# A change to a kernel

A Trainium2 kernel in raw Bass. Each change is traced through the code before it is run; then its result is given, and at the end why.

## The inputs

The reference program's inputs, by name, type and shape:

~~~text
L0_attn_hidden_states: float32 [2, 512, 512]
L0_attn_Wq: float32 [512, 4096]
L0_attn_bq: float32 [4096]
L0_attn_Wk: float32 [512, 4096]
L0_attn_bk: float32 [4096]
L0_attn_Wv: float32 [512, 4096]
L0_attn_bv: float32 [4096]
L0_attn_Wo: float32 [4096, 512]
L0_attn_bo: float32 [512]
L0_attn_gq: float32 [4096]
L0_attn_gk: float32 [4096]
L0_ffn_W_base: float32 [512, 512]
L0_ffn_b_base: float32 [512]
L0_ffn_W_gate: float32 [8, 512]
L0_ffn_W_thr: float32 [1, 512]
L0_ffn_b_thr: float32 [1]
L0_ffn_A: float32 [8, 16, 512]
L0_ffn_B: float32 [8, 512, 16]
~~~

## The kernel

This version passes the check below. Parts that the changes do not touch are left out, as marked.

~~~python
from contextlib import ExitStack
import concourse.bass as bass
from concourse import mybir
F32 = mybir.dt.float32
F32R = mybir.dt.float32r
F16 = mybir.dt.float16
ALU = mybir.AluOpType
ACT = mybir.ActivationFunctionType
AX = mybir.AxisListType
P = 128
def build(nc, x, w_qk, w_vo, tables, bo, w_base, w_in, b_t, b_base, b_thr, out):
    NT = x.shape[0]
    D = x.shape[2]
    C = D // P
    HEADS = w_qk.shape[0]
    INNER = HEADS * P
    PAIRS = HEADS // 2
    TB = NT // 2
    S = TB * P
    TOK = NT * P
    E = 8
# ... lines 22 to 33 stand in the diff
            return stack.enter_context(nc.sbuf_tensor(name, shape, dt))
        def sem(name):
            return ctx.enter_context(nc.semaphore(name))
        ps = ctx.enter_context(nc.psum_tensor("ps", [P, 8, 512], F32))
        SCORE, YB, VB, OB = 0, 4, 6, 7
        X_UP, W_UP, QK_UP, P_UP = 2.0 ** 10, 2.0 ** 14, 2.0 ** 9, 2.0 ** 14
# ... lines 40 to 45 stand in the diff
        SUMS = (5, 5, 7, 1)
        Z = ((4, 5, 6, 7), (7, 6, 7, 6))
        HIDDEN = (2, 2)
        BASE = ((0, 1, 4, 5), (7, 6, 0, 1))
        HW = (3, 4)
        LAST = (1, 2)
        y = sb("y", [P, NT, D])
        xh = sb("xh", [P, C, TOK], F16)
        xl = sb("xl", [P, C, TOK], F16)
        ident = sb("ident", [P, P])
        ones = sb("ones", [P, P])
        tab = sb("tab", [P, 5, HEADS])
        wv_stage = sb("wv_stage", [P, C, 2 * P])
# ... lines 59 to 66 stand in the diff
        var_eps = sb("var_eps", [P, 4, NT])
        rstd = sb("rstd", [P, 4, NT])
        nmr = sb("nmr", [P, 4, NT])
# ... lines 70 to 106 left out
        with ExitStack() as a_only:
# ... lines 108 to 111 left out
            acc = sb("acc", [P, 2, TOK], F32, a_only)
            qk_out = sb("qk_out", [P, 2, 2, 2, S], F32, a_only)
            q_s = sb("q_s", [P, 2, TOK], F32, a_only)
            u_stage = sb("u_stage", [P, 2, 2 * D], F32, a_only)
        with ExitStack() as b_only:
            vh = sb("vh", [P, NT, 2 * P], F16, b_only)
# ... lines 118 to 135 stand in the diff
        k_hi = sb("k_hi", [P, 2, S], F16)
        k_lo = sb("k_lo", [P, 2, S], F16)
        rms_row = sb("rms_row", [P, 2, TOK])
        def factors(b):
            return rms_row[:, 0, b * S:(b + 1) * S]
# ... lines 141 to 148 stand in the diff
                return x_first[:, t, :]
            return qk_in[:, 2:4, :, :].rearrange("p a w n -> p (a w) n")[:, t - TB, :]
        hw = rms_row[:, 0, :].rearrange("p (b n) -> p b n", b=2)
        bb = wv_stage[:, 0:2, :].rearrange("p a n -> p (a n)")
        g_e = sb("g_e", [P, NT, E])
# ... lines 154 to 159 stand in the diff
        g_s = tab[:, 0:3, :].rearrange("p a h -> p (a h)")[:, 0:10 * NT].rearrange("p (k t) -> p k t", t=NT)
        x_loaded = [sem(f"x_loaded{t}") for t in range(NT)]
        tab_loaded = sem("tab_loaded")
# ... lines 163 to 190 left out
        wv_lo_ready = sem("wv_lo_ready")
        wo_hi_ready = sem("wo_hi_ready")
        wo_lo_ready = sem("wo_lo_ready")
# ... lines 194 to 225 left out
        q_hi_ready = sem("q_hi_ready")
# ... lines 227 to 259 left out
        in_loaded = sem("in_loaded")
        bt_loaded = sem("bt_loaded")
        wb_loaded = sem("wb_loaded")
        thr_loaded = sem("thr_loaded")
        x_first_loaded = sem("x_first_loaded")
# ... lines 265 to 270 stand in the diff
        x_reloaded = sem("x_reloaded")
        y_shifted = sem("y_shifted")
        x_added = sem("x_added")
# ... lines 274 to 277 left out
        zh_ready = sem("zh_ready")
        zl_ready = sem("zl_ready")
        hidden_ready = sem("hidden_ready")
        gate_in = sem("gate_in")
        gate_exp = sem("gate_exp")
        hw_ready = sem("hw_ready")
        hw_turned = sem("hw_turned")
        hw_hi_ready = sem("hw_hi_ready")
        hw_lo_ready = sem("hw_lo_ready")
# ... lines 287 to 291 left out
        def f32(ap):
            return ap.bitcast(F32)
        block = ctx.enter_context(nc.Block())
        @block.sync
        def _(sp):
# ... lines 297 to 324 left out
            def store_qk(h, par, b, count):
                sp.wait_ge(k_out_ready, count)
                sp.sem_inc(u_begun, 1)
                sp.wait_ge(q_lo_ready, count)
# ... lines 329 to 366 left out
            sp.dma_start(wv_stage[:, :, :].rearrange("p c n -> p (c n)"), w_vo[0]).then_inc(wv_loaded, 16)
            phase_a(2, -1)
            phase_a(2, 0)
            sp.dma_start(wo_stage[:, :, :].rearrange("p h n -> p (h n)"), w_vo[PAIRS]).then_inc(wo_loaded, 16)
# ... lines 371 to 379 left out
            sp.dma_start(tops_v[:, :], vo_top_scratch[0:1].broadcast_to([P, P])).then_inc(v_tops_loaded, 16)
# ... lines 381 to 393 left out
            sp.dma_start(tops_o[:, :], vo_top_scratch[1:2].broadcast_to([P, P])).then_inc(o_tops_loaded, 16)
            sp.wait_ge(wv_lo_ready, 2)
            sp.dma_start(wv_stage[:, :, :].rearrange("p c n -> p (c n)"), w_vo[1]).then_inc(wv_loaded, 16)
            for s in range(2, 4):
                load_qk(0, s)
            def load_wv(p):
                sp.wait_ge(wv_lo_ready, 2 * p + 4)
# ... lines 401 to 404 left out
            def load_wo(p):
                sp.wait_ge(wo_lo_ready, 2 * p + 2)
                sp.dma_start(wo_stage[:, :, :], w_vo[bass.ds(p + PAIRS + 1, 1)].rearrange(
                    "a p (h n) -> p (a h) n", h=2)).then_inc(wo_loaded, 16)
            def step(p, s, first=False, weights=True, more=True):
                n = 4 * p + s
                if more:
                    sp.wait_ge(scores_ready, 4 * n + 4)
                    load_qk(p + 1, s)
                    if s == 1 and not first:
                        load_wo(p)
                    if s == 3 and weights and not first:
                        load_wv(p)
                sp.wait_ge(high_ready, 4 * n + 4)
                sp.sem_inc(turn_begun, 1)
                if not (first and s < 2):
                    sp.wait_ge(o_product, n - 1)
                    sp.sem_inc(turn_begun, 1)
                sp.dma_start_transpose(pair_k[:, s % 2, 0].rearrange("p i k q -> p (i k) q"),
                                       pair_q[:, 0].rearrange("p i k -> p (i k)")).then_inc(high_turned, 16)
                sp.wait_ge(low_ready, 4 * n + 4)
                sp.sem_inc(turn_begun, 1)
                sp.dma_start_transpose(pair_k[:, s % 2, 1].rearrange("p i k q -> p (i k) q"),
                                       pair_q[:, 1].rearrange("p i k -> p (i k)")).then_inc(low_turned, 16)
# ... lines 429 to 433 left out
                    store_last(0)
            load_wv(0)
            for s in range(4):
# ... lines 437 to 442 stand in the diff
            with sp.Fori(2, PAIRS - 2) as p:
                for s in range(4):
# ... lines 445 to 458 stand in the diff
            for t in range(TB):
                sp.dma_start(x_again(t), x[t]).then_inc(x_first_loaded, 16)
            step(PAIRS - 1, 3, more=False)
            sp.wait_ge(scores_ready, 16 * PAIRS)
            for t in range(TB, NT):
                sp.dma_start(x_again(t), x[t]).then_inc(x_reloaded, 16)
            for t, by, count in ((0, 1, 1), (1, 1, 2), (2, 1, 3), (3, 1, 4), (4, 0, 1), (5, 0, 2), (6, 0, 3),
                                 (7, 1, 5)):
                sp.wait_ge(out_ready[by], count)
# ... lines 468 to 470 left out
        def _(pool):
# ... lines 472 to 479 left out
            def inverse_root(dst, src, done):
                roots[0] += 1
                pool.wait_ge(var_ready, roots[0])
                pool.tensor_tensor(dst, src, minus_half[:, 0:src.shape[1]], ALU.pow).then_inc(done, 1)
# ... lines 484 to 489 left out
            def low_q(par, b, count):
                pool.wait_ge(q_hi_ready, count)
                pool.tensor_tensor(pair(qk_out[:, par, b, 1, :])[:, 1, :], q_s[:, par, b * S:(b + 1) * S],
                                   pair(qk_out[:, par, b, 1, :])[:, 0, :], ALU.subtract).then_inc(q_lo_ready, 1)
            def add_batch(h, par, b, sq):
                cols = slice(b * S, (b + 1) * S)
                pool.wait_ge(acc_ready, 4 * h + 6 + 2 * b)
                for w in range(2):
                    pool.wait_ge(sq_ready, sq + w)
                    pool.tensor_tensor(acc[:, w, cols], acc[:, w, cols], squares[:, par, w, cols],
                                       ALU.add).then_inc(acc_ready, 1)
# ... lines 501 to 515 left out
            def split_weights(hi_ready, lo_ready, count, lo, stage, hi, up, done):
                pool.wait_ge(hi_ready, count)
                pool.sem_inc(o_begun, 1)
                pool.tensor_scalar(stage, stage, up, None, ALU.mult).then_inc(w_scaled, 1)
                pool.wait_ge(w_scaled, done)
                pool.tensor_tensor(lo, stage, hi, ALU.subtract).then_inc(lo_ready, 1)
# ... lines 522 to 531 left out
            def add_squares(pos, done):
                par, g = BY_BATCH[pos]
                w, cols = g % 2, slice(g // 2 * S, (g // 2 + 1) * S)
                pool.wait_ge(acc_ready, done)
                pool.wait_ge(sq_ready, 8 * (PAIRS - 1) + pos + 1)
                pool.tensor_tensor(acc[:, w, cols], acc[:, w, cols], squares[:, par, w, cols],
                                   ALU.add).then_inc(acc_ready, 1)
            def rms_roots(b):
                cols = slice(NT * b, NT * b + NT)
# ... lines 541 to 546 left out
            def low_k(s, m):
                pool.wait_ge(qk_hi_ready, m + 1)
                pool.tensor_tensor(k_lo[:, s % 2, :], qk_in[:, s, 0, :], k_hi[:, s % 2, :],
                                   ALU.subtract).then_inc(qk_lo_ready, 1)
# ... lines 551 to 568 left out
            def split_o(s, n):
                sl, b = s % 2, s // 2
                cols = slice(b * S, (b + 1) * S)
                pool.wait_ge(o_t_ready, n + 1)
                pool.sem_inc(o_begun, 1)
                pool.tensor_copy(oth[:, sl, cols], o_t[:, sl, :]).then_inc(oth_ready, 1)
                pool.wait_ge(oth_ready, n + 1)
                pool.tensor_tensor(otl[:, sl, cols], o_t[:, sl, :], oth[:, sl, cols],
                                   ALU.subtract).then_inc(otl_ready, 1)
            def step(p, s, par, prepare=True, weights=True):
                n = 4 * p + s
                split_o((s - 2) % 4, n - 2)
                if prepare:
                    scale_k(p + s // 2, (s + 2) % 4)
                if weights:
                    if s == 0:
                        split_wo(p, par, 1, n - 2)
                    if s == 1:
                        split_wv(p + 1, 1 - par, 0, n - 2)
                    if s == 2:
                        split_wv(p + 1, 1 - par, 2, n - 2)
                    if s == 3:
                        split_wo(p + 1, 1 - par, 0, n - 2)
                if prepare:
                    low_k((s + 2) % 4, n + 2)
# ... lines 594 to 612 left out
                    step(2 * i + 1, s, 1)
            for s in range(4):
                step(PAIRS - 2, s, 0)
# ... lines 616 to 624 stand in the diff
            low_base(2)
# ... lines 626 to 635 stand in the diff
                pool.tensor_tensor(y[:, t, :], y[:, t, :], x_again(t), ALU.add).then_inc(out_ready[0], 1)
            ln_roots(1, 0, TB)
            ln_roots(2, 0, TB)
# ... lines 639 to 649 left out
        def _(act):
            def high_wa(h, slot):
                act.wait_ge(qk_up_ready, h + 1)
                for w in range(2):
                    act.activation(wa_hi[:, slot, w], wa_stage[:, slot, w], ACT.Copy,
                                   scale=qk_up[:, slot, w:w + 1]).then_inc(wa_hi_ready, 1)
            def norm_x(*tiles):
                for t in tiles:
                    act.wait_ge(nmr_ready, t // 2 + 1)
                    act.activation(y[:, t, :], y[:, t, :], ACT.Identity, bias=nmr[:, 0, t:t + 1],
                                   scale=rstd[:, 0, t:t + 1]).then_inc(x_normed[0], 1)
            def high_x(b):
                for t in range(TB * b, TB * b + TB):
                    act.wait_ge(x_turned, t + 1)
                    act.activation(xh[:, :, t * P:(t + 1) * P],
                                   ps[:, X[t], :].rearrange("p (c n) -> p c n", c=C), ACT.Copy,
                                   scale=X_UP).then_inc(xh_ready, 1)
# ... lines 667 to 675 left out
            def bias_columns(h, par):
                act.activation(q_k_bias[:, par, :], tab[:, 0:2, bass.ds(h, 1)].rearrange(
                    "p w a -> p (w a)"), ACT.Copy, scale=X_UP).then_inc(bias_ready, 1)
            def square(par, g, slot, count):
                w, b = g % 2, g // 2
                act.wait_ge(qk_product, count)
                act.activation(squares[:, par, w, b * S:(b + 1) * S], ps[:, 4 * par + g, :],
                               ACT.Square, bias=q_k_bias[:, par, w:w + 1],
                               scale=qk_down[:, slot, w:w + 1]).then_inc(sq_ready, 1)
            def query(par, g, slot):
                b = g // 2
                act.activation(q_s[:, par, b * S:(b + 1) * S], ps[:, 4 * par + g, :], ACT.Identity,
                               bias=q_b[:, slot:slot + 1], scale=Q_DOWN).then_inc(q_s_ready, 1)
                act.activation(pair(qk_out[:, par, b, 1, :])[:, 0, :], ps[:, 4 * par + g, :], ACT.Identity,
                               bias=q_b[:, slot:slot + 1], scale=Q_DOWN).then_inc(q_hi_ready, 1)
# ... lines 691 to 720 left out
            def split_wv(pair, slot, c):
                act.activation(wv_hi[:, slot, c:c + 2, :], wv_stage[:, c:c + 2, :],
                               ACT.Copy, scale=v_up[:, :]).then_inc(wv_hi_ready, 1)
            def split_wo(pair, slot, h):
                act.activation(wo_hi[:, slot, h, :], wo_stage[:, h, :], ACT.Copy,
                               scale=o_up[:, :]).then_inc(wo_hi_ready, 1)
# ... lines 727 to 759 left out
            def evacuate_o(h, s, n):
                act.wait_ge(o_product, n + 1)
                act.sem_inc(o_begun, 1)
                act.activation(o_t[:, s % 2, :], ps[:, OB, :], ACT.Identity, bias=tab[:, 4, bass.ds(h, 1)],
                               scale=O_DOWN).then_inc(o_t_ready, 1)
            def last_high(h):
                bank = (OB, VB)[h]
# ... lines 767 to 781 left out
            def exponentials(n, sl, i):
                act.wait_ge(max_ready, 4 * n + i + 1)
                act.activation(ps[:, SCORE + i, :], ps[:, SCORE + i, :], ACT.Exp, bias=neg_max[:, sl, i:i + 1],
                               scale=-1.0, accum_out=row_sum[:, sl, i:i + 1]).then_inc(exp_ready, 1)
            def high_halves(n, sl, i, first=False):
# ... lines 787 to 790 left out
                act.activation(pair_q[:, 0, i, :], ps[:, SCORE + i, :], ACT.Identity,
                               scale=row_inv[:, sl, i:i + 1]).then_inc(high_ready, 1)
            def output(p, s):
                evacuate_o(2 * p + s % 2 - (0 if s >= 2 else 2), (s - 2) % 4, 4 * p + s - 2)
            def step(p, s, par, weights, value=True, prepare=True):
                n = 4 * p + s
                sl = s % 2
                output(p, s)
                for i in range(TB):
                    exponentials(n, sl, i)
                if prepare:
                    high_k((s + 2) % 4, n + 2)
                for i in range(TB):
                    high_halves(n, sl, i)
                if value:
                    evacuate_v(n + 2, 2 * ((s + 1) % 4), VB)
                weights()
# ... lines 808 to 870 left out
            with act.Fori(1, PAIRS // 2 - 1) as i:
                pair_of_heads(2 * i, 0)
                pair_of_heads(2 * i + 1, 1)
# ... lines 874 to 888 stand in the diff
            def shift(b):
                act.wait_ge(nmr_ready, 5 + 2 * b)
                act.wait_ge(z_ready[1], 2 * b + 2)
# ... lines 892 to 894 left out
            def make_z(b):
                act.wait_ge(nmr_ready, 6 + 2 * b)
                for k in range(0, TB, 2):
# ... lines 898 to 900 left out
                    act.activation(z[:, k, :], y[:, t, :], ACT.Identity, bias=nmr[:, 2, t:t + 1],
                                   scale=rstd[:, 2, t:t + 1]).then_inc(z_ready[0], 1)
            def high_z(b, tiles):
                for t in (TB * b + k for k in tiles):
# ... lines 905 to 920 stand in the diff
                               scale=rstd[:, 3, t:t + 1]).then_inc(ffn_normed, 1)
            step(PAIRS - 1, 3, 1, nothing, value=False, prepare=False)
            squares_left(1, 0)
# ... lines 924 to 944 left out
        def _(pe):
# ... lines 946 to 976 left out
            def q_or_k(par, g, slot):
                w, b = g % 2, g // 2
                cols = slice(b * S, (b + 1) * S)
# ... lines 980 to 1023 left out
            def v_item(slot, tile, bank):
                for k in range(2):
                    cols = slice((tile + k) * P, (tile + k + 1) * P)
# ... lines 1027 to 1059 left out
            def y_item(slot, tile, bank):
                cols = slice(tile * P, (tile + 1) * P)
# ... lines 1062 to 1095 left out
            def step(p, s, par):
                n = 4 * p + s
                pe.wait_ge(qk_lo_ready, n + 1)
                scores(n, s)
                values(p, s, par, n)
                rows(p, s, par, n)
                attend(n - 1, (s - 1) % 2, (s - 1) % 4 // 2)
# ... lines 1103 to 1123 left out
            pe.wait_ge(wv_lo_ready, 4)
# ... lines 1125 to 1156 left out
            pe.wait_ge(wo_lo_ready, 2 * PAIRS)
# ... lines 1158 to 1177 left out
            def last_rows(h):
                for t in range(TB):
                    cols = slice((TB + t) * P, (TB + t + 1) * P)
# ... lines 1181 to 1190 left out
            def turn_z(b, tiles):
                for k in tiles:
                    pe.wait_ge(z_ready[k % 2], 2 * b + k // 2 + 1)
                    for c in range(C):
                        ins = pe.transpose(ps[:, Z[b][k], c * P:(c + 1) * P],
                                           z[:, k, c * P:(c + 1) * P], ident[:, :])
                    ins.then_inc(z_turned, 1)
            def hidden(b, tiles):
                for k in tiles:
# ... lines 1200 to 1210 stand in the diff
                cols = slice((TB * b + k) * P, (TB * b + k + 1) * P)
                for c in parts:
                    three(ps[:, BASE[b][k], :], (zh[:, c, cols], zl[:, c, cols]),
                          (wb_hi[:, c, :], wb_lo[:, c, :]), c == 0, False)
# ... lines 1215 to 1219 left out
            def experts(b, k):
                pe.wait_ge(hw_lo_ready, b + 1)
                cols = slice(k * P, (k + 1) * P)
# ... lines 1223 to 1225 left out
            pe.wait_ge(ffn_lo_ready, 2 + C)
# ... lines 1227 to 1234 left out
            pe.wait_ge(zl_ready, TB + 1)
            turn_z(1, (2,))
            pe.wait_ge(zl_ready, TB + 2)
# ... lines 1238 to 1252 left out
            rows, cols = slice((NT - 1) * P, NT * P), slice((TB - 1) * P, TB * P)
# ... lines 1254 to 1261 left out
        def _(dve):
            links, measured, roots = [0], [0], [0]
            def link(ins):
                links[0] += 1
                ins.then_inc(chain, 1)
                dve.wait_ge(chain, links[0])
            def y_tile(t):
                return y[:, t, :]
            def tile_stats(src, stage, t):
                dve.bn_stats(stats[:, stage, t, :], src(t)).then_inc(stats_ready, 1)
            def tile_moments(stage, t):
                measured[0] += 1
                dve.wait_ge(stats_ready, measured[0])
                dve.bn_aggr(mv[:, stage, t, :], stats[:, stage, t, :]).then_inc(mv_ready, 1)
# ... lines 1276 to 1283 left out
            def variances(stage, t, k):
                tiles = slice(t, t + k)
                dve.wait_ge(mv_ready, measured[0])
                dve.tensor_scalar(var_eps[:, stage, tiles], mv[:, stage, tiles, 1], LN_EPS, None,
                                  ALU.add).then_inc(var_ready, 1)
# ... lines 1289 to 1301 left out
            def with_bias(h):
                if h == 0:
                    dve.wait_ge(tab_loaded, 16)
                    dve.tensor_reduce(b_abs[:, :], tab[:, 0, 0:2].unsqueeze(2), AX.X, ALU.max,
                                      apply_absolute_value=True).then_inc(b_abs_ready, 1)
# ... lines 1307 to 1376 left out
            def scale_tables():
                dve.wait_ge(exp_scale_ready, 3)
                dve.reciprocal(gain_up[:, :], gain_down[:, :]).then_inc(gain_step, 1)
                dve.tensor_reduce(vo_top[:, 0:1], tab[:, 4, :], AX.X, ALU.max,
                                  apply_absolute_value=True).then_inc(gain_step, 1)
# ... lines 1382 to 1395 left out
            def low_x(tiles):
                for t in tiles:
                    dve.wait_ge(xh_ready, t + 1)
                    cols = slice(t * P, (t + 1) * P)
# ... lines 1400 to 1447 left out
            def largest_of_unit(u, slot, count):
                dve.wait_ge(u_loaded[slot], count)
                dve.sem_inc(col_begun, 1)
                dve.tensor_reduce(vo_top[:, bass.ds(u + 1, 1)], u_stage[:, slot, :], AX.X, ALU.max,
                                  apply_absolute_value=True).then_inc(u_top_ready, 1)
# ... lines 1453 to 1528 left out
            def mean_squares(b, bank):
                cols = slice(NT * b, NT * b + NT)
# ... lines 1531 to 1585 left out
            def add_last_y(count, tile, bank):
                dve.wait_ge(y_product, count)
# ... lines 1588 to 1593 left out
            def variances_left(stage, b):
                tiles = slice(TB * b, TB * b + TB)
                dve.wait_ge(left_ready, NT * b + TB * stage)
                dve.tensor_scalar(var_eps[:, stage, tiles], left_sq[:, stage, tiles], 1.0 / D, LN_EPS, ALU.mult,
                                  ALU.add).then_inc(var_ready, 1)
# ... lines 1599 to 1602 left out
            def last_low(h):
                dve.wait_ge(last_high_ready, h + 1)
                dve.tensor_tensor(otl[:, h, S:2 * S], ps[:, (OB, VB)[h], :], oth[:, h, S:2 * S],
                                  ALU.subtract).then_inc(last_low_ready, 1)
# ... lines 1607 to 1613 left out
            def inverses(n, sl):
                dve.wait_ge(exp_ready, 4 * n + 4)
                dve.reciprocal(row_rec[:, sl, :], row_sum[:, sl, :]).then_inc(rec_ready, 1)
# ... lines 1617 to 1619 left out
            def low_halves(n, sl, i, first=False):
# ... lines 1621 to 1623 left out
                dve.scalar_tensor_tensor(out=pair_q[:, 1, i, :], in0=ps[:, SCORE + i, :],
                                         scalar=row_inv[:, sl, i:i + 1],
                                         in1=pair_q[:, 0, i, :], op0=ALU.mult,
                                         op1=ALU.subtract).then_inc(low_ready, 1)
# ... lines 1628 to 1630 left out
            def step(p, s, par, value=True, rows=True, down=True, to=None):
                n = 4 * p + s
                sl = s % 2
                maxima(n, sl)
                if rows:
                    add_rows((s - 1) % 4, n - 1, to)
                inverses(n, sl)
                for i in range(TB):
                    low_halves(n, sl, i)
                if value:
                    split_v(n + 2, 2 * ((s + 1) % 4), VB)
                if down:
                    scores_down(n + 1, 2 * p + (s + 1) % 2 + (2 if s == 3 else 0), 1 - sl, (s + 1) % 4 // 2)
# ... lines 1644 to 1670 left out
            for i in range(TB):
                low_halves(2, 0, i)
            scores_down(3, 1, 1, 1)
# ... lines 1674 to 1688 stand in the diff
                if t < TB:
                    dve.wait_ge(x_first_loaded, 16 * TB)
                else:
                    dve.wait_ge(x_reloaded, 16 * TB)
                dve.scalar_tensor_tensor(out=y[:, t, :], in0=y[:, t, :], scalar=rstd[:, 1, t:t + 1],
                                         in1=x_again(t), op0=ALU.mult, op1=ALU.add,
# ... lines 1695 to 1705 left out
            def make_z(b):
                for k in range(1, TB, 2):
# ... lines 1708 to 1710 left out
                    dve.tensor_scalar(z[:, k, :], y[:, t, :], neg_mean[:, 2, t:t + 1], rstd[:, 2, t:t + 1],
                                      ALU.add, ALU.mult).then_inc(z_ready[1], 1)
            def low_z(k, b):
# ... lines 1714 to 1721 stand in the diff
                return g_s[:, k, TB * b:TB * b + TB].unsqueeze(2).broadcast_to([P, TB, E])
            def gate_arguments(b):
                gb = slice(TB * b, TB * b + TB)
                dve.wait_ge(hidden_ready, b + 1)
                if b == 0:
                    dve.wait_ge(thr_loaded, 16)
# ... lines 1728 to 1735 stand in the diff
                dve.tensor_scalar(g_s[:, 5, gb], g_s[:, 1, gb], 8.0, 8.0, ALU.mult, ALU.add)
                link(dve.tensor_reduce(g_s[:, 3, gb], g_e[:, gb, :], AX.X, ALU.add))
                dve.reciprocal(g_s[:, 6, gb], g_s[:, 5, gb])
                link(dve.reciprocal(g_s[:, 4, gb], g_s[:, 3, gb]))
                link(dve.tensor_tensor(g_p[:, gb, :], g_e[:, gb, :], over_experts(b, 4), ALU.mult))
                link(dve.tensor_tensor(g_w[:, gb, :], g_p[:, gb, :], over_experts(b, 6), ALU.subtract))
# ... lines 1742 to 1746 left out
                link(dve.scalar_tensor_tensor(out=g_s[:, 9, gb], in0=g_s[:, 7, gb], scalar=0.5,
                                              in1=g_s[:, 8, gb], op0=ALU.mult, op1=ALU.add))
                link(dve.reciprocal(g_s[:, 7, gb], g_s[:, 9, gb]))
                link(dve.tensor_tensor(g_w[:, gb, :], g_p[:, gb, :], over_experts(b, 7), ALU.mult))
                dve.tensor_tensor(hw[:, b, :].rearrange("p (t e r) -> p t e r", e=E, r=R),
                                  both(b)[:, :, 0:P].rearrange("p t (e r) -> p t e r", r=R),
                                  g_w[:, gb, :].unsqueeze(3).broadcast_to([P, TB, E, R]),
# ... lines 1754 to 1764 stand in the diff
                dve.tensor_tensor(y[:, t, :], y[:, t, :], x_again(t), ALU.add).then_inc(out_ready[1], 1)
            N = 4 * PAIRS - 2
            step(PAIRS - 1, 2, 1)
# ... lines 1768 to 1775 left out
            for t, bank in ((1, YB + 1), (2, YB), (3, SCORE)):
                add_last_y(added + t + 1, t, bank).then_inc(y_added, 1)
# ... lines 1778 to 1837 left out
            for t in range(TB, NT - 1):
                link(add_bias(t))
                if t > TB:
                    offset(t - 1)
                moments(x_again, 3, (t,))
                variances(3, t, 1)
            t = NT - 1
# ... lines 1845 to 1859 stand in the diff
                                     in1=y[:, t, :], op0=ALU.mult, op1=ALU.add).then_inc(out_ready[1], 1)
def kernel(L0_attn_hidden_states, L0_attn_Wq, L0_attn_bq, L0_attn_Wk, L0_attn_bk, L0_attn_Wv, L0_attn_bv,
           L0_attn_Wo, L0_attn_bo, L0_attn_gq, L0_attn_gk, L0_ffn_W_base, L0_ffn_b_base, L0_ffn_W_gate,
           L0_ffn_W_thr, L0_ffn_b_thr, L0_ffn_A, L0_ffn_B):
    import numpy as np
# ... lines 1865 to 1867 left out
    D, C = x.shape[-1], x.shape[-1] // P
    inner = L0_attn_Wq.shape[1]
    heads = inner // P
    def by_head(w, n):
        return np.asarray(w).reshape(C, P, inner // n, n).transpose(2, 1, 0, 3)
    def chunks(w):
        return np.asarray(w).reshape(C, P, -1).transpose(1, 0, 2)
    def columns(v):
        return np.asarray(v).reshape(heads, P).T
    def on_all(v):
# ... lines 1878 to 1885 stand in the diff
        "w_vo": np.concatenate([by_head(L0_attn_Wv, 2 * P).reshape(heads // 2, P, -1), np.asarray(
            L0_attn_Wo).reshape(heads // 2, 2, P, D).transpose(0, 2, 1, 3).reshape(heads // 2, P, -1)]),
        "tables": np.stack([columns(v) for v in (L0_attn_bq, L0_attn_bk, L0_attn_gq, L0_attn_gk, L0_attn_bv)],
                           axis=1),
# ... lines 1890 to 1904 left out
~~~

## The check

Each version is built for the chip and then run in the instruction-level simulator with its race detector on. The run must end, and the outputs must be finite and agree with the reference within bounds. A version can fail by a data race, a semaphore race, a deadlock, NaN or inf, wrong values, a read of memory that it has not written, or a refusal by the build. The simulator fills memory that was never written with NaN and refuses most reads of bytes that still belong to an earlier tile. The race detector takes semaphore waits and drains, with what follows from them, as order. Queue order serves between TensorE's matmuls and transposes, except in the row-tile case below; on another engine it does not order a compute instruction's write after an earlier compute instruction's read, whatever the distance. It also counts as data races, when nothing orders them, two engines on one PSUM bank and 32-partition quadrant, reads included; two matmuls from different row tiles of one tiling mode into one bank and quadrant; and two Pool instructions in which different Q7 cores both read or both write the same 16 partitions, the cores being counted from each operand's start partition. A wait on an engine's compute instruction covers its earlier compute instructions. Most reads of SBUF or PSUM bytes last written under another tensor's name are refused, padding included.

## Change 1, to the kernel above

~~~diff
--- before.py
+++ after.py
@@ -22,12 +22,14 @@
     R = P // E
     IN = P + E + 1
     WIDE = 2 * P
+    IN_STEP = w_in.shape[2]
     LN_EPS, RMS_EPS = 1e-5, 1e-6
     SCORE_SCALE = float(P) ** -0.5
     assert C == TB == 4 and S == 512
     BY_BATCH = [(par, g) for b in range(2) for par in range(2) for g in (2 * b, 2 * b + 1)]
     vo_top_scratch = nc.dram_tensor("vo_top_scratch", [2, P], F32, kind="Internal").ap()
     qk_top_scratch = nc.dram_tensor("qk_top_scratch", [HEADS, P, 2], F32, kind="Internal").ap()
+    ffn_top_scratch = nc.dram_tensor("ffn_top_scratch", [1, P, 4], F32, kind="Internal").ap()
     q_k_scratch = nc.dram_tensor("q_k_scratch", [HEADS, 2, P, 2, S], F32, kind="Internal").ap()
     with ExitStack() as ctx:
         def sb(name, shape, dt=F32, stack=ctx):
@@ -40,6 +42,7 @@
         V_DOWN = 2.0 ** 15 / (D * W_UP * X_UP)
         Q_DOWN = 2.0 ** 14 / (D * W_UP * X_UP)
         O_DOWN = 0.5 / P_UP
+        H_DOWN = 2.0 ** 15 / (2 * D * W_UP * X_UP)
         B_UP = W_UP * X_UP * V_DOWN * 0.5 / W_UP
         LEAST = 1e-20
         X = (0, 1, 2, 3, 2, 3, 6, 7)
@@ -59,8 +62,8 @@
         wv_hi = sb("wv_hi", [P, 2, C, 2 * P], F16)
         wv_lo = sb("wv_lo", [P, 2, C, 2 * P], F16)
         wo_stage = sb("wo_stage", [P, 2, D])
-        bt_hi = sb("bt_hi", [P, D], F32R)
-        bt_lo = sb("bt_lo", [P, D], F32R)
+        bt_hi = sb("bt_hi", [P, D], F16)
+        bt_lo = sb("bt_lo", [P, D], F16)
         thr_bias = sb("thr_bias", [P, 1])
         stats = sb("stats", [P, 4, NT, 6])
         mv = sb("mv", [P, 4, NT, 2])
@@ -118,18 +121,18 @@
             vl = sb("vl", [P, NT, 2 * P], F16, b_only)
             pair_k = sb("pair_k", [P, 2, 2, TB, TB, P], F16, b_only)
             pair_q = sb("pair_q", [P, 2, TB, S], F16, b_only)
-        zh = sb("zh", [P, C, TOK], F32R)
-        zl = sb("zl", [P, C, TOK], F32R)
+        zh = sb("zh", [P, C, TOK], F16)
+        zl = sb("zl", [P, C, TOK], F16)
         oth = sb("oth", [P, 2, TOK], F16)
         otl = sb("otl", [P, 2, TOK], F16)
         o_t = sb("o_t", [P, 2, S])
         x_first = sb("x_first", [P, TB, S])
-        hw_hi = sb("hw_hi", [P, 2, S], F32R)
-        hw_lo = sb("hw_lo", [P, 2, S], F32R)
-        wb_hi = sb("wb_hi", [P, C, D], F32R)[:, :, :]
-        wb_lo = sb("wb_lo", [P, C, D], F32R)[:, :, :]
-        in_hi = sb("in_hi", [P, w_in.shape[1]], F32R)[:, :]
-        in_lo = sb("in_lo", [P, w_in.shape[1]], F32R)[:, :]
+        hw_hi = sb("hw_hi", [P, 2, S], F16)
+        hw_lo = sb("hw_lo", [P, 2, S], F16)
+        wb_hi = sb("wb_hi", [P, C, D], F16)
+        wb_lo = sb("wb_lo", [P, C, D], F16)
+        in_hi = sb("in_hi", [P, C, IN_STEP], F16)
+        in_lo = sb("in_lo", [P, C, IN_STEP], F16)
         wo_hi = sb("wo_hi", [P, 2, 2, D], F16)
         wo_lo = sb("wo_lo", [P, 2, 2, D], F16)
         qk_in = sb("qk_in", [P, 4, 2, S])
@@ -141,8 +144,8 @@
         def pair(ap):
             return ap.bitcast(F16).rearrange("p (w n) -> p w n", w=2)
         wb_stage = x_first[:, :, :]
-        in_stage = wo_stage[:, :, :].rearrange("p h n -> p (h n)")[:, 0:w_in.shape[1]]
-        bt_stage = wv_stage[:, 2:4, :].rearrange("p a n -> p (a n)")
+        in_stage = sb("in_stage", [P, C, IN_STEP])
+        bt_stage = sb("bt_stage", [P, D])
         z = qk_in[:, 0:2, :, :].rearrange("p a w n -> p (a w) n")
         def x_again(t):
             if t < TB:
@@ -154,6 +157,12 @@
         total = sb("total", [P, 3, NT])
         neg_mean = sb("neg_mean", [P, 3, NT])
         left_sq = sb("left_sq", [P, 3, NT])
+        ffn_top = sb("ffn_top", [P, 4])
+        ffn_tops = sb("ffn_tops", [P, P, 4])
+        ffn_most = sb("ffn_most", [P, 4])
+        ffn_by = sb("ffn_by", [P, 7])
+        wb_up = sb("wb_up", [P, 1])
+        bt_up = sb("bt_up", [P, 1])
         last_stats = sb("last_stats", [P, 2, 6])
         g_p = ones[:, 0:NT * E].rearrange("p (t e) -> p t e", e=E)
         g_w = ones[:, NT * E:2 * NT * E].rearrange("p (t e) -> p t e", e=E)
@@ -265,6 +274,10 @@
         last_high_ready = sem("last_high_ready")
         last_scaled = sem("last_scaled")
         last_low_ready = sem("last_low_ready")
+        ffn_top_ready = sem("ffn_top_ready")
+        ffn_top_stored = sem("ffn_top_stored")
+        ffn_tops_loaded = sem("ffn_tops_loaded")
+        ffn_by_ready = sem("ffn_by_ready")
         ffn_hi_ready = sem("ffn_hi_ready")
         ffn_lo_ready = sem("ffn_lo_ready")
         bb_loaded = sem("bb_loaded")
@@ -437,6 +450,12 @@
                 step(1, s)
                 if s > 0:
                     store_last(s)
+                if s < 2:
+                    sp.dma_start(wb_stage[:, 2 * s:2 * s + 2, :], w_base[:, 2 * s:2 * s + 2, :]).then_inc(wb_loaded, 16)
+                if s == 2:
+                    sp.dma_start(in_stage[:, :, :], w_in).then_inc(in_loaded, 16)
+                if s == 3:
+                    sp.dma_start(bt_stage[:, :], b_t).then_inc(bt_loaded, 16)
             for par in range(2):
                 for b in range(2):
                     sp.wait_ge(stored[par][b], 16 * PAIRS)
@@ -445,14 +464,16 @@
                     step(p, s)
             for s in range(4):
                 step(PAIRS - 2, s, weights=False)
-                sp.dma_start(wb_stage[:, s, :], w_base[:, s, :]).then_inc(wb_loaded, 16)
-            sp.wait_ge(wv_lo_ready, 2 * PAIRS)
-            sp.dma_start(bt_stage, b_t).then_inc(bt_loaded, 16)
+                if s == 1:
+                    sp.wait_ge(ffn_top_ready, 4)
+                    sp.dma_start(ffn_top_scratch[0], ffn_top[:, :]).then_inc(ffn_top_stored, 16)
+                if s == 2:
+                    sp.wait_ge(ffn_top_stored, 16)
+                    sp.dma_start(ffn_tops[:, :, :], ffn_top_scratch.broadcast_to([P, P, 4])).then_inc(ffn_tops_loaded, 16)
             sp.dma_start(thr_bias[:, :], b_thr).then_inc(thr_loaded, 16)
             step(PAIRS - 1, 0, more=False)
-            sp.wait_ge(wo_lo_ready, 2 * PAIRS)
-            sp.dma_start(in_stage, w_in).then_inc(in_loaded, 16)
             step(PAIRS - 1, 1, more=False)
+            sp.wait_ge(wv_lo_ready, 2 * PAIRS)
             sp.dma_start(bb, b_base).then_inc(bb_loaded, 16)
             step(PAIRS - 1, 2, more=False)
             sp.wait_ge(ffn_lo_ready, C)
@@ -616,9 +637,8 @@
             step(PAIRS - 1, 0, 1)
             step(PAIRS - 1, 1, 1, weights=False)
             def low_base(c):
-                pool.wait_ge(ffn_hi_ready, c + 1)
-                pool.tensor_tensor(wb_lo[:, c, :], wb_stage[:, c, :], f32(wb_hi)[:, c, :],
-                                   ALU.subtract).then_inc(ffn_lo_ready, 1)
+                split_weights(ffn_hi_ready, ffn_lo_ready, c + 1, wb_lo[:, c, :], wb_stage[:, c, :],
+                              wb_hi[:, c, :], wb_up[:, :], 4 * PAIRS - 5 + c)
             low_base(0)
             low_base(1)
             step(PAIRS - 1, 2, 1, prepare=False, weights=False)
@@ -626,10 +646,10 @@
             low_base(3)
             step(PAIRS - 1, 3, 1, prepare=False, weights=False)
             pool.wait_ge(inv_ready, 4 * PAIRS)
-            pool.wait_ge(ffn_hi_ready, C + 1)
-            pool.tensor_tensor(bt_lo[:, :], bt_stage, f32(bt_hi[:, :]), ALU.subtract).then_inc(ffn_lo_ready, 1)
-            pool.wait_ge(ffn_hi_ready, C + 2)
-            pool.tensor_tensor(in_lo, in_stage, f32(in_hi), ALU.subtract).then_inc(ffn_lo_ready, 1)
+            split_weights(ffn_hi_ready, ffn_lo_ready, C + 1, bt_lo[:, :], bt_stage[:, :], bt_hi[:, :],
+                          bt_up[:, :], 4 * PAIRS - 1)
+            split_weights(ffn_hi_ready, ffn_lo_ready, C + 2, in_lo[:, :, 0:IN], in_stage[:, :, 0:IN],
+                          in_hi[:, :, 0:IN], ffn_by[:, 1:2], 4 * PAIRS)
             def add_ffn(t):
                 pool.wait_ge(y_shifted, t + 1)
                 pool.wait_ge(ffn_normed, t + 1)
@@ -874,15 +894,15 @@
             pair_of_heads(PAIRS - 2, 0)
             def high_base(*chunks):
                 def some():
-                    act.wait_ge(wb_loaded, 16 * C)
+                    act.wait_ge(ffn_by_ready, 1)
                     for c in chunks:
-                        act.activation(wb_hi[:, c, :], wb_stage[:, c, :], ACT.Copy).then_inc(ffn_hi_ready, 1)
+                        act.activation(wb_hi[:, c, :], wb_stage[:, c, :], ACT.Copy,
+                                       scale=wb_up[:, :]).then_inc(ffn_hi_ready, 1)
                 return some
             def high_others():
-                act.wait_ge(bt_loaded, 16)
-                act.activation(bt_hi[:, :], bt_stage, ACT.Copy).then_inc(ffn_hi_ready, 1)
-                act.wait_ge(in_loaded, 16)
-                act.activation(in_hi, in_stage, ACT.Copy).then_inc(ffn_hi_ready, 1)
+                act.activation(bt_hi[:, :], bt_stage[:, :], ACT.Copy, scale=bt_up[:, :]).then_inc(ffn_hi_ready, 1)
+                act.activation(in_hi[:, :, 0:IN], in_stage[:, :, 0:IN], ACT.Copy,
+                               scale=ffn_by[:, 1:2]).then_inc(ffn_hi_ready, 1)
             step(PAIRS - 1, 0, 1, high_base(0, 1))
             step(PAIRS - 1, 1, 1, high_base(2, 3))
             step(PAIRS - 1, 2, 1, high_others, prepare=False)
@@ -905,16 +925,16 @@
                     act.wait_ge(z_turned, t + 1)
                     act.activation(zh[:, :, t * P:(t + 1) * P],
                                    ps[:, Z[b][t % TB], :].rearrange("p (c n) -> p c n", c=C),
-                                   ACT.Copy).then_inc(zh_ready, 1)
+                                   ACT.Copy, scale=X_UP).then_inc(zh_ready, 1)
             def gate_exps(b):
                 gb = slice(TB * b, TB * b + TB)
                 act.wait_ge(gate_in, 2 * b + 1)
-                act.activation(g_e[:, gb, :], g_e[:, gb, :], ACT.Exp).then_inc(gate_exp, 1)
+                act.activation(g_e[:, gb, :], g_e[:, gb, :], ACT.Exp, scale=ffn_by[:, 2:3]).then_inc(gate_exp, 1)
                 act.wait_ge(gate_in, 2 * b + 2)
                 act.activation(g_s[:, 1, gb], g_s[:, 0, gb], ACT.Exp, scale=-1.0).then_inc(gate_exp, 1)
             def high_hw(b):
                 act.wait_ge(hw_turned, b + 1)
-                act.activation(hw_hi[:, b, :], ps[:, HW[b], :], ACT.Copy).then_inc(hw_hi_ready, 1)
+                act.activation(hw_hi[:, b, :], ps[:, HW[b], :], ACT.Copy, scale=H_DOWN).then_inc(hw_hi_ready, 1)
             def norm_ffn(t, count):
                 act.wait_ge(nmr_ready, count)
                 act.activation(x_again(t), x_again(t), ACT.Identity, bias=nmr[:, 3, t:t + 1],
@@ -1200,11 +1220,10 @@
                     t = TB * b + k
                     pe.wait_ge(zl_ready, t + 1)
                     cols = slice(t * P, (t + 1) * P)
-                    half = slice(WIDE * (k % 2), WIDE * (k % 2 + 1))
+                    half = slice(WIDE * (k % 2), WIDE * (k % 2) + IN)
                     for c in range(C):
-                        rhs = slice(c * IN, c * IN + WIDE)
                         ins = three(ps[:, HIDDEN[b] + k // 2, half], (zh[:, c, cols], zl[:, c, cols]),
-                                    (in_hi[:, rhs], in_lo[:, rhs]), c == 0, c == C - 1)
+                                    (in_hi[:, c, 0:IN], in_lo[:, c, 0:IN]), c == 0, c == C - 1)
                     if k == TB - 1:
                         ins.then_inc(hidden_ready, 1)
             def base(b, k, parts=range(C)):
@@ -1674,15 +1693,43 @@
             step(0, 3, 0, rows=False)
             dve.wait_ge(y_down_ready, 1)
             dve.wait_ge(y_set, 16)
+            def largest_of_last(k, loaded, count, weights):
+                dve.wait_ge(loaded, count)
+                dve.tensor_reduce(ffn_top[:, k:k + 1], weights, AX.X, ALU.max,
+                                  apply_absolute_value=True).then_inc(ffn_top_ready, 1)
             for s in range(4):
                 step(1, s, 1, to=NT - 1)
+                if s >= 2:
+                    k = s - 2
+                    largest_of_last(k, wb_loaded, 16 * k + 16,
+                                    wb_stage[:, 2 * k:2 * k + 2, :].rearrange("p c n -> p (c n)"))
             with dve.Fori(1, PAIRS // 2 - 1) as i:
                 for s in range(4):
                     step(2 * i, s, 0)
                 for s in range(4):
                     step(2 * i + 1, s, 1)
-            for s in range(4):
-                step(PAIRS - 2, s, 0)
+            def last_factors():
+                dve.wait_ge(ffn_tops_loaded, 16)
+                link(dve.tensor_reduce(ffn_most[:, :], ffn_tops[:, :, :].rearrange("p q w -> p w q"), AX.X, ALU.max))
+                dve.tensor_scalar(ffn_by[:, 4:5], ffn_most[:, 0:1], ffn_most[:, 1:2], LEAST, ALU.max, ALU.max)
+                link(dve.tensor_scalar(ffn_by[:, 0:1], ffn_most[:, 2:3], LEAST, 1.0 / W_UP, ALU.max, ALU.mult))
+                dve.reciprocal(ffn_by[:, 1:2], ffn_by[:, 0:1])
+                dve.tensor_scalar(ffn_by[:, 2:3], ffn_by[:, 0:1], 1.0 / X_UP, None, ALU.mult)
+                link(dve.tensor_scalar(ffn_by[:, 3:4], ffn_most[:, 3:4], ffn_by[:, 0:1], 1.0 / (X_UP * H_DOWN * W_UP),
+                                       ALU.mult, ALU.mult))
+                link(dve.tensor_scalar(ffn_by[:, 5:6], ffn_by[:, 4:5], 1.0 / (X_UP * W_UP), ffn_by[:, 3:4],
+                                       ALU.mult, ALU.max))
+                link(dve.reciprocal(ffn_by[:, 6:7], ffn_by[:, 5:6]))
+                link(dve.tensor_scalar(wb_up[:, :], ffn_by[:, 6:7], 1.0 / X_UP, None, ALU.mult))
+                dve.tensor_scalar(bt_up[:, :], ffn_by[:, 6:7], ffn_by[:, 0:1], 1.0 / (X_UP * H_DOWN),
+                                  ALU.mult, ALU.mult).then_inc(ffn_by_ready, 1)
+            step(PAIRS - 2, 0, 0)
+            largest_of_last(2, in_loaded, 16, in_stage[:, :, :].rearrange("p c n -> p (c n)"))
+            step(PAIRS - 2, 1, 0)
+            largest_of_last(3, bt_loaded, 16, bt_stage[:, :])
+            step(PAIRS - 2, 2, 0)
+            step(PAIRS - 2, 3, 0)
+            last_factors()
             step(PAIRS - 1, 0, 1)
             step(PAIRS - 1, 1, 1)
             def add_x(t):
@@ -1714,8 +1761,9 @@
                 t = TB * b + k
                 dve.wait_ge(zh_ready, t + 1)
                 cols = slice(t * P, (t + 1) * P)
-                dve.tensor_tensor(zl[:, :, cols], ps[:, Z[b][k], :].rearrange("p (c n) -> p c n", c=C),
-                                  f32(zh[:, :, cols]), ALU.subtract).then_inc(zl_ready, 1)
+                dve.scalar_tensor_tensor(out=zl[:, :, cols], in0=ps[:, Z[b][k], :].rearrange("p (c n) -> p c n", c=C),
+                                         scalar=X_UP, in1=zh[:, :, cols], op0=ALU.mult,
+                                         op1=ALU.subtract).then_inc(zl_ready, 1)
             def both(b):
                 return ps[:, HIDDEN[b]:HIDDEN[b] + 2, :].rearrange("p j (i n) -> p (j i) n", n=WIDE)
             def over_experts(b, k):
@@ -1728,8 +1776,8 @@
                 link(dve.tensor_reduce(g_s[:, 2, gb], both(b)[:, :, P:P + E], AX.X, ALU.max))
                 dve.tensor_tensor(g_e[:, gb, :], both(b)[:, :, P:P + E], over_experts(b, 2),
                                   ALU.subtract).then_inc(gate_in, 1)
-                dve.tensor_scalar(g_s[:, 0, gb], both(b)[:, :, P + E], thr_bias[:, 0:1], None,
-                                  ALU.add).then_inc(gate_in, 1)
+                dve.tensor_scalar(g_s[:, 0, gb], both(b)[:, :, P + E], ffn_by[:, 2:3], thr_bias[:, 0:1],
+                                  ALU.mult, ALU.add).then_inc(gate_in, 1)
             def gates(b, between=None):
                 gb = slice(TB * b, TB * b + TB)
                 dve.wait_ge(gate_exp, 2 * b + 2)
@@ -1754,11 +1802,12 @@
                                   ALU.mult).then_inc(hw_ready, 1)
             def low_hw(b):
                 dve.wait_ge(hw_hi_ready, b + 1)
-                dve.tensor_tensor(hw_lo[:, b, :], ps[:, HW[b], :], f32(hw_hi[:, b, :]),
-                                  ALU.subtract).then_inc(hw_lo_ready, 1)
+                dve.scalar_tensor_tensor(out=hw_lo[:, b, :], in0=ps[:, HW[b], :], scalar=H_DOWN, in1=hw_hi[:, b, :],
+                                         op0=ALU.mult, op1=ALU.subtract).then_inc(hw_lo_ready, 1)
             def add_bias(t):
                 dve.wait_ge(ffn_product, t + 1)
-                return dve.tensor_tensor(x_again(t), ps[:, BASE[t // TB][t % TB], :], bb, ALU.add)
+                return dve.scalar_tensor_tensor(out=x_again(t), in0=ps[:, BASE[t // TB][t % TB], :],
+                                                scalar=ffn_by[:, 5:6], in1=bb, op0=ALU.mult, op1=ALU.add)
             def add_ffn(t):
                 dve.wait_ge(y_shifted, t + 1)
                 dve.wait_ge(ffn_normed, t + 1)
@@ -1845,15 +1894,15 @@
             halves = [slice(half * D // 2, (half + 1) * D // 2) for half in range(2)]
             for half, (bank, n) in enumerate(zip(LAST, halves)):
                 dve.wait_ge(ffn_product, t + 1 + half)
-                link(dve.tensor_tensor(x_again(t)[:, n], ps[:, bank, n], bb[:, n], ALU.add))
-                link(dve.bn_stats(last_stats[:, half, :], x_again(t)[:, n]))
+                link(dve.scalar_tensor_tensor(out=ps[:, bank, n], in0=ps[:, bank, n], scalar=ffn_by[:, 5:6],
+                                              in1=bb[:, n], op0=ALU.mult, op1=ALU.add))
+                link(dve.bn_stats(last_stats[:, half, :], ps[:, bank, n]))
                 if half == 0:
                     offset(t - 1)
             link(dve.bn_aggr(mv[:, 3, t, :], last_stats[:, :, :].rearrange("p h n -> p (h n)")))
             dve.tensor_scalar(var_eps[:, 3, t:t + 1], mv[:, 3, t, 1:2], LN_EPS, None, ALU.add).then_inc(var_ready, 1)
             for bank, n in zip(LAST, halves):
-                link(dve.scalar_tensor_tensor(out=x_again(t)[:, n], in0=ps[:, bank, n], scalar=mv[:, 3, t, 0:1],
-                                              in1=bb[:, n], op0=ALU.subtract, op1=ALU.add))
+                link(dve.tensor_scalar(x_again(t)[:, n], ps[:, bank, n], mv[:, 3, t, 0:1], None, ALU.subtract))
             dve.wait_ge(y_shifted, NT)
             wait_roots()
             dve.scalar_tensor_tensor(out=y[:, t, :], in0=x_again(t), scalar=rstd[:, 3, t:t + 1],
@@ -1878,8 +1927,7 @@
         return np.broadcast_to(np.asarray(v), (P, v.shape[0]))
     gate = np.concatenate([np.asarray(L0_ffn_W_gate), np.asarray(L0_ffn_W_thr)])
     a_gate = chunks(np.concatenate([np.asarray(L0_ffn_A).reshape(-1, D), gate]).T)
-    pad = 2 * P - a_gate.shape[2]
-    a_gate = np.concatenate([a_gate.reshape(P, -1), np.zeros((P, pad), a_gate.dtype)], axis=1)
+    a_gate = np.concatenate([a_gate, np.zeros((P, C, 192 - a_gate.shape[2]), a_gate.dtype)], axis=2)
     arrays = {
         "x": x.reshape(-1, P, D),
         "w_qk": np.stack([by_head(L0_attn_Wq, P), by_head(L0_attn_Wk, P)], axis=2),
~~~

### Trace

1. Hunks in order.
- `IN_STEP` comes from `w_in.shape[2]`; `ffn_top_scratch` is a new DRAM tensor; `H_DOWN` is new.
- `bt_*`, `zh/zl`, `hw_*`, `wb_*` and `in_*` go from F32R to F16; `in_*` becomes [P, C, IN_STEP].
- `in_stage` and `bt_stage` become their own tensors; `wb_stage` stays on `x_first`.
- `ffn_top`, `ffn_tops`, `ffn_most`, `ffn_by`, `wb_up` and `bt_up` are new, with four semaphores.
- SP: weight loads move to pair 1, there is a scratch round trip in pair PAIRS-2, and the `wv_lo_ready` wait moves to before `bb`.
- Pool: low halves go through `split_weights`.
- ACT: scales are added. PE: the rhs slices change.
- DVE: `largest_of_last`, `last_factors`, scaled low halves and a last tile kept in PSUM.
- Host: `w_in` is padded to 192 columns.

2. Space and shapes. `zh` and `zl` fall from 16 KiB to 8 KiB each per partition. `in_stage` adds 4·192·4 = 3072 bytes, and `bt_stage` and `ffn_tops` add 2048 each. Growth is negative overall. IN = 128+8+1 = 137, below 192, and the PE halves are columns 0:137 and 256:393, inside one bank. The whole `in_stage` is loaded, so the maximum reads only written bytes.

3. SP loads. After `step(1, 0)` SP issues `wb_stage[:, 0:2]` and after `step(1, 1)` it issues `wb_stage[:, 2:4]`, both `.then_inc(wb_loaded, 16)`. `in_loaded` and `bt_loaded` each get one DMA. Nothing printed uses `x_first` before that except as `wb_stage`, and the x reload into `x_first` remains after `sp.wait_ge(ffn_lo_ready, C)`.

4. DVE waits on them. After `step(1, 2)` it runs `largest_of_last(0, wb_loaded, 16*0+16, ...)`, hence `wait_ge(wb_loaded, 16)`, reading chunks 0 and 1. After `step(1, 3)` it waits for 32 and reads chunks 2 and 3.
Question: can the wait for 16 be met by the second DMA's increments?
SP never waits on `wb_loaded` between the two issues. Its `step(1, 1)` waits on `scores_ready`, `wo_lo_ready`, `high_ready`, `o_product` and `low_ready`; these come from the attention pipeline, and the printed consumers of `wb_stage` are all later. DVE's first wait on `wb_loaded` comes after its `step(1, 2)`, so it cannot have held back the second issue.

5. Both DMAs can therefore be in flight at once on one semaphore. The Trainium skill's DMA page says that a DMA's 16 counts come from separately finishing engines, and that with two DMAs sharing a semaphore the wait for the first can pass through the second's early completions. For example, if nothing else orders DVE after DMA 0, 10 counts from DMA 0 and 6 from DMA 1 make 16 while chunks 0 and 1 are incomplete. The same page says that issue on one queue does not give completion order. Elapsed time (a whole step) is no ordering. By the printed lines, the wait for 16 could thus be met by different increments.

6. Comparison with the removed code: ACT waited `wb_loaded` at 16 * C, the total of four DMAs, where a mixture does no harm. `x_first_loaded` and `x_reloaded` are likewise waited on only at 16 * TB. The new partial wait is of another kind. The second wait, 32, is the total and is sound.

7. Scratch round trip: does it deadlock? SP waits `ffn_top_ready` 4 after issuing `step(PAIRS-2, 1)`. DVE gives the fourth increment after its own `step(PAIRS-2, 1)`. That step's `scores_down(n + 1)` concerns scores whose inputs SP loaded one pair earlier through `load_qk(p + 1, s)`, and transposes through n are already issued. The bodies of `scores_down` and `scores` are omitted, but no printed line needs a later SP issue. `ffn_top_stored` 16 orders the DRAM write before the broadcast read, and DVE waits `ffn_tops_loaded` only in `last_factors`, after SP's issue following s = 2.

8. `last_factors`. `by[0]` is linked before `by[1]`, `by[2]` and `by[3]` read it. `by[4]` is not itself linked, but the next link covers earlier DVE instructions. `by[5]`, `by[6]` and `wb_up` are linked. ACT's `ffn_by_ready` wait covers every factor, and Pool follows through `ffn_hi_ready`.

9. Scale arithmetic. Base: z·X_UP times w·by6/X_UP gives z·w·by6. Experts: hidden is h·X_UP/by0, then H_DOWN, times bt·by6·by0/(X_UP·H_DOWN), giving h·bt·by6. Multiplying by `by[5]` restores both. Since `by[5]` is the larger bound, scaled weights stay at most 2^14. Gate logits carry X_UP/by0, undone by `by[2]` in the exponent and threshold. Normalised z over 512 values is at most about 22.6, times 1024 about 23170, inside fp16.

10. `w_scaled` counts. The last earlier split is in `step(PAIRS-1, 0)`, with n-2 = 4·PAIRS-6. The new ones are 4·PAIRS-5+c for c = 0..3, ending 4·PAIRS-2, then 4·PAIRS-1 and 4·PAIRS. The sequence is unbroken. The extra `o_begun` increments have no printed waiter.

11. In-place scaling by Pool of `wb_stage` comes after ACT's read (`ffn_hi_ready`), and DVE's maxima precede `ffn_by_ready`. The `bb` load keeps its `wv_lo_ready` wait. `in_stage` no longer occupies `wo_stage`, so dropping that `wo_lo_ready` wait leaves no exposed overwrite.

12. Last tile: DVE writes PSUM in fp32, with one PSUM tensor input, SBUF `bb` and a [P, 1] scalar, which is legal. Bank 1 is read after `ffn_product` t+1 while PE may fill bank 2, another bank. The final subtraction reads linked results.

13. Weighing. Space, legality, scales, counts and the round trip close on printed lines. The partial wait `wb_loaded >= 16` with a second unordered DMA on the same semaphore does not close on printed lines. It is first met in pair 1, before the other new waits. The same hole, unless lines left out close it, would leave the read of chunks 0 and 1 unordered, with the wait as the root of it. Forecast: the version is refused for a semaphore race on `wb_loaded`.

Verdict before the run: it fails with a semaphore race (chance of passing: 17 in 100).

### Result

The version failed with a data race.

~~~text
RaceCondition: Single-core race (core 0)
WRITE(qk_out) without proper synchronization with prior op WRITE(qk_in) that updates qk_loaded1 to 16, but this WRITE only waited on qk_loaded1 >= 0. The prior op is SDMA packets on HWDGE queue of SP (qSPDynamicHW) engines 0,1,2,3,4,5,6,7,8,9,10,11,12,13,14,15 (#196 on engine 0).
Prior Instruction I-531 :  SP DMACopy out=[dt.float32@qk_in_set+1024:[[4096, 128], [1, 1024]]] in=[dt.float32@q_k_scratch_set+262144:[[1024, 128], [1, 1024]]] queue=qSPDynamicHW mode=Copy oob_is_err=True cce_op=AluOpType.bypass single_packet=False ant_dge_precooked=True  update:S[qk_loaded1]+=16
Current Instruction I-1857 : ACT Activation out=[dt.float16@qk_out_set+5120:[[8192, 128], [1, 512]]] in=[dt.float32@ps_set+2048:[[4096, 128], [1, 512]], dt.float32@q_b_set+3:[[4, 128], [1, 1]], 0.0000019073486328125, 0] func=ActivationFunctionType.Identity  update:S[q_hi_ready]++1
~~~

## Trying a fix

Prior write: SP's load into `qk_in` row 1, bytes 4096 to 8191. Current write: ACT's `query` into `qk_out`, bytes 10240 to 11263. The tensors now overlap. `qk_out` lives in `a_only`, whose space is reused by the allocations from `zh` on. The F16 lines from `zh` to `in_lo` take about 30 KiB from under `qk_in`, so it slides down into phase A's space. Likewise `b_only` holds 32 KiB, formerly covered by `zh` and `zl`; now `oth`, `otl`, `o_t` and `x_first` enter live `pair_k` and `pair_q`. A repair must restore the offsets. Wider F16 rows do so tensor by tensor, preserving the row starts too; a wait would leave the live overlaps. Step 5's separate race on `wb_loaded` gets an SP wait between its two loads.

~~~diff
--- before.py
+++ after.py
@@ -122,16 +122,16 @@
             pair_k = sb("pair_k", [P, 2, 2, TB, TB, P], F16, b_only)
             pair_q = sb("pair_q", [P, 2, TB, S], F16, b_only)
-        zh = sb("zh", [P, C, TOK], F16)
-        zl = sb("zl", [P, C, TOK], F16)
+        zh = sb("zh", [P, C, 2 * TOK], F16)[:, :, 0:TOK]
+        zl = sb("zl", [P, C, 2 * TOK], F16)[:, :, 0:TOK]
         oth = sb("oth", [P, 2, TOK], F16)
         otl = sb("otl", [P, 2, TOK], F16)
         o_t = sb("o_t", [P, 2, S])
         x_first = sb("x_first", [P, TB, S])
-        hw_hi = sb("hw_hi", [P, 2, S], F16)
-        hw_lo = sb("hw_lo", [P, 2, S], F16)
-        wb_hi = sb("wb_hi", [P, C, D], F16)
-        wb_lo = sb("wb_lo", [P, C, D], F16)
-        in_hi = sb("in_hi", [P, C, IN_STEP], F16)
-        in_lo = sb("in_lo", [P, C, IN_STEP], F16)
+        hw_hi = sb("hw_hi", [P, 2, 2 * S], F16)[:, :, 0:S]
+        hw_lo = sb("hw_lo", [P, 2, 2 * S], F16)[:, :, 0:S]
+        wb_hi = sb("wb_hi", [P, C, 2 * D], F16)[:, :, 0:D]
+        wb_lo = sb("wb_lo", [P, C, 2 * D], F16)[:, :, 0:D]
+        in_hi = sb("in_hi", [P, C, 2 * IN_STEP], F16)[:, :, 0:IN_STEP]
+        in_lo = sb("in_lo", [P, C, 2 * IN_STEP], F16)[:, :, 0:IN_STEP]
         wo_hi = sb("wo_hi", [P, 2, 2, D], F16)
         wo_lo = sb("wo_lo", [P, 2, 2, D], F16)
@@ -452,4 +452,5 @@
                     store_last(s)
                 if s < 2:
+                    sp.wait_ge(wb_loaded, 16 * s)
                     sp.dma_start(wb_stage[:, 2 * s:2 * s + 2, :], w_base[:, 2 * s:2 * s + 2, :]).then_inc(wb_loaded, 16)
                 if s == 2:
~~~

The wider rows return `oth` through `wb_lo` to their passing offsets and put `qk_in` about 0.8 KiB above its old one, clear of `qk_out`. The SP wait orders the second load's increments after the first's and waits only for an issued DMA, so it cannot deadlock. The separate stages and `ffn_tops` now make the total about 6 KiB larger than before the change; whether it fits rests on left-out allocations. Hidden ordering or accuracy faults remain possible, but passing is likelier. Chance of passing: 68 in 100.

The patched version passed the check.

The run confirms that the patched layout passes; nothing was run on a chip. The patch cures the overlap, keeps F16 arithmetic and gives up the saved space. "A repair must restore the offsets" is false: clear space suffices. "Preserving the row starts too" fails for `in_hi` and `in_lo`: 548-byte rows became 768. "Step 5's separate race" rests on left-out lines; the SP wait, never tested alone, may be unneeded order.

## Why change 1 failed

The message and the allocation code give the rule: an address follows from the sizes taken before it, and a closed scope's bytes are handed out again.

Before the change, `qk_in` began 91352 bytes into that region, leaving alignment aside. That distance, not a wait, protected the prefetch during projection.

A chip would be harmed: two unordered writers share bytes, so values loaded into `qk_in` or queries written to `qk_out` can be lost (not run).

The trace in hindsight. Step 2 drew too much from a true sum: "Growth is negative overall." It took shrinkage as harmless and checked only the limit, although the printed shapes of `b_only`, `zh` and `zl` already showed later tensors entering space in use.

Step 3 looked for users of `x_first` by name only; at the unpatched offsets `wb_stage`'s first load in pair 1 would overwrite part of a live `pair_q`. Step 11 likewise traced names, not addresses.

Steps 4, 5 and 13 forecast a semaphore race on `wb_loaded`. The failing run names another race, and the patched version adds a wait between the two loads, so neither run shows that the check would refuse the original lines. By the Trainium skill's DMA page, a wait that counts only the first of two DMAs in flight on one semaphore is a chip hazard, unless lines left out order the two or order the waiter after the first. Step 13 was also wrong that space closes on printed lines; that rested on step 2.

To carry over. When a change resizes or moves tensors in a closed allocation scope or after it, recompute the bytes of those and of every later tensor against the closed scopes' tensors, and ask which of those are still in use when the later one is first written.
